# A change to a kernel

A Trainium2 kernel in raw Bass. Each change is traced through the code before it is run; then its result is given, and at the end why.

## The inputs

From the reference program:

~~~python
kernel_name = 'mk_prb_d1_jaxref_r8_3a6730'
~~~

The reference program's inputs, by name, type and shape:

~~~text
L0_attn_x: float32 [4, 512, 128]
L0_attn_Wqkv: float32 [128, 384]
L0_attn_Wout: float32 [128, 128]
L0_attn_head_scales: float32 [8]
L0_attn_head_dirs: float32 [8, 3]
L0_ffn_wqkv: float32 [2, 128, 1536]
L0_ffn_q_scale: float32 [2, 64]
L0_ffn_k_scale: float32 [2, 64]
L0_ffn_wo: float32 [2, 512, 128]
L0_ffn_ln_g: float32 [2, 128]
L0_ffn_ln_b: float32 [2, 128]
L0_ffn_w1: float32 [2, 128, 682]
L0_ffn_b1: float32 [2, 682]
L0_ffn_w2: float32 [2, 341, 128]
L0_ffn_b2: float32 [2, 128]
~~~

## The kernel

This version passes the check below. Parts that the changes do not touch are left out, as marked.

~~~python
from contextlib import ExitStack
import numpy as np
import concourse.bass as bass
from concourse import mybir
F32 = mybir.dt.float32
BF16 = mybir.dt.bfloat16
ALU = mybir.AluOpType
ACT = mybir.ActivationFunctionType
AX = mybir.AxisListType
P = 128
B, T, D = 4, 512, 128
NT = T // P
EPS = 1e-5
NEG = -1e30
MH, MD = 8, 16
GH = 4
TERMS = [(0, 0), (0, 1), (0, 2), (1, 0), (1, 1), (2, 0)]
KS = MD * len(TERMS)
KM = KS + 3
DEPTH, FH, FD, WIN = 2, 8, 64, 64
INNER = FH * FD
NP = FH // 2
HID = int(D * 4 * 2 / 3)
CH = [(c, min(P, HID - c)) for c in range(0, HID, P)]
QK_SCALE = 8.0
NB = 2
TURNS = B // NB
GROUPS = [(l, bb) for l in range(DEPTH) for bb in range(NB)]
TILES = [(l, bb, t) for l, bb in GROUPS for t in range(NT)]
NTL = len(TILES)
HELD, RING = 2, 5
def max_units(g):
    h = GH * g
    return ([([h + i], 3) for i in range(4)] + [([h + i], 2) for i in range(4)]
            + [([h, h + 1], 1), ([h + 2, h + 3], 1), ([h, h + 1, h + 2, h + 3], 0)])
def exp_units(g):
    h = GH * g
    return ([([h + i], 0) for i in range(4)] + [([h + i], 1) for i in range(4)]
            + [([h, h + 1], 2), ([h + 2, h + 3], 2), ([h, h + 1, h + 2, h + 3], 3)])
NPM = 8
NU = 11
UNITS_OF_J = [range(0, 4), range(4, 8), range(8, 10), range(10, 11)]
FIRST_FILL = 3
SLOT = (("ropeT", 1), ("pv", 2), ("tail", 0), ("fill", 0), ("score", 1), ("exp", 1), ("qkv", 0), ("sums", 0),
        ("fill", 1), ("norm", 0), ("tail", 1), ("weights", 1), ("rope", 0), ("wT", 1), ("fill", 2), ("tail", 2))
TAIL = (("wo", 2, 1), ("h2", 2, 1), ("mean", 2, 2), ("var", 3, 1), ("rstd", 3, 2), ("mlp", 4, 1))
FILL = (2, 3, 1)
LAST_FILL = 3
def fillers():
    out = []
    for bb in range(NB):
        out += [("mmax", bb, g, k) for g in range(2) for k in range(NU)] + [("mmaxT", bb)]
    for bb in range(NB):
        for g in range(2):
            out += [("mexp", bb, g, k) for k in range(6)] + [("mpv", bb, g, 0)]
            out += [("mexp", bb, g, k) for k in range(6, 10)] + [("mpv", bb, g, 1)]
            out += [("mexp", bb, g, 10), ("mpv", bb, g, 2), ("mpv", bb, g, 3), ("mden", bb, g)]
        out += [("mout", bb)]
    return out
def order():
    out = [("xT", 0), ("hT", 0, 0)]
    fill = fillers()
    late = {}
    for gi, (l, bb) in enumerate(GROUPS):
        for what, after, place in TAIL:
            at = NT * gi + NT - 1 + after, place
            late.setdefault(at, []).append((what, gi))
            if what == "mlp" and l + 1 < DEPTH:
                late[at].append(("hT", l + 1, bb))
    for s in range(NTL + 2):
        for what, i in SLOT:
            if what == "fill":
                if s >= FIRST_FILL:
                    out += fill[:FILL[i]]
                    del fill[:FILL[i]]
            elif what == "tail":
                out += late.pop((s, i), [])
            elif 0 <= s - i < NTL:
                out.append((what, s - i))
                if (what, s) == ("sums", 0):
                    out += [x for bb in range(1, NB) for x in (("xT", bb), ("hT", 0, bb))]
                if what == "norm" and s < NB:
                    out.append(("mqkv", s))
    for at in sorted(late):
        for step in late[at]:
            out += [step] + fill[:LAST_FILL]
            del fill[:LAST_FILL]
    return out + fill + [("yT", bb) for bb in range(NB)]
UNITS = {"xT": 1, "mqkv": 3, "qkv": 3, "ropeT": 2, "score": 2, "wT": 2, "pv": 1,
         "wo": 1, "mean": 1, "var": 1, "rstd": 1, "mlp": 2 * len(CH) + 1, "yT": 1, "mmax": 1, "mmaxT": 1,
         "mexp": 1, "mpv": 0, "hT": 0, "h2": 0, "sums": 0, "norm": 0, "rope": 0, "exp": 0, "weights": 0,
         "mden": 1, "mout": 1}
IDENT, MEAN, DEN, CAUS, CAUST, WIN1, WINE, WIN0 = range(8)
N_CONST = WIN0 + 1
def constants():
    m = np.zeros((N_CONST, P, P), np.float32)
    k, n = np.arange(P)[:, None], np.arange(P)[None, :]
    m[IDENT] = k == n
    m[MEAN] = 1.0 / D
    m[DEN] = k == 32 * (n // 32) + MD
    m[CAUS] = np.where(n <= k, 0.0, NEG)
    m[CAUST] = np.where(n >= k, 0.0, NEG)
    i = k % WIN
    win = np.where(np.where(n < WIN, n >= i, n - WIN <= i), 0.0, NEG)
    m[WIN1] = win
    m[WINE] = np.roll(win, WIN, axis=1)
    m[WIN0] = np.where(n < WIN, m[WINE], NEG)
    f = np.float32
    half = np.arange(0, FD, 2).astype(f)
    t = np.arange(T).astype(f)
    freqs = t[:, None] * (f(1.0) / f(10000.0) ** (half / f(FD)))[None, :]
    base = (half + f(0.4 * FD)) / f(1.4 * FD)
    scale = base[None, :] ** ((t - T // 2) / f(WIN // 2))[:, None]
    cos, sin, scale = (np.concatenate([a, a], 1).astype(f) for a in (np.cos(freqs), np.sin(freqs), scale))
    sin[:, :FD // 2] *= -1
    rope = np.stack([cos * scale * f(QK_SCALE), sin * scale * f(QK_SCALE), cos / scale, sin / scale]).astype(f)
    return m, rope
def build(nc, x, Wqkv, Wout, head_scales, head_dirs, wqkv, q_scale, k_scale, wo, ln_g, ln_b, w1, b1, w2, b2,
          consts, rope, out):
    steps = order()
    bank_of, before, nth, count, held, ring = {}, {}, {}, {}, [], []
    for st in steps:
        for i in range(UNITS[st[0]]):
            u = st + (i,)
            nth[u] = count.get(st[0], 0)
            count[st[0]] = nth[u] + 1
            turns, first, size = (held, 0, HELD) if st[0] == "qkv" and i < 2 else (ring, HELD, RING)
            bank_of[u] = first + len(turns) % size
            before[u] = turns[-size] if len(turns) >= size else None
            turns.append(u)
    with ExitStack() as ctx:
        def sb(name, shape, dt=F32):
            return ctx.enter_context(nc.sbuf_tensor(name, shape, dt))
        def sem(name):
            return ctx.enter_context(nc.semaphore(name))
        ps = ctx.enter_context(nc.psum_tensor("ps", [P, HELD + RING, 512], F32))
        spill = nc.dram_tensor("spill", (NB, 2, P, 3, T), BF16, kind="Internal").ap()
        acc = ctx.enter_context(nc.psum_tensor("acc", [P, 512], F32))
# ... lines 139 to 171 left out
        pm = sb("pm", [P, NPM, 512])
        oraw = sb("oraw", [P, 2, 512])
        mrec = sb("mrec", [P, 512])
        aT = sb("aT", [P, NB, T])
        sq = sb("sq", [P, 2 * FH, FD])
# ... lines 177 to 195 left out
        rl = sb("rl", [P, NT])
        wake = sb("wake", [P, 1])
        mhalf = sb("mhalf", [P, B * NT])
        gl = sb("gl", [P, len(CH), T])
        xn = pT[:, :, :, :, :].rearrange("p w c a i -> p (w c a i)").rearrange("p (b t d) -> p b t d", b=NB, t=NT)
# ... lines 201 to 208 left out
        NG, NCH = len(GROUPS), len(CH)
# ... lines 210 to 228 left out
        done = {k: sem("pe_" + k) for k in count}
        s_mpv = sem("pe_mpv")
        s_ln = sem("x_stats_of_turn")
        s_wake = sem("act_awake")
        s_xn = sem("x_normed")
        s_xT = sem("xT_ready")
# ... lines 235 to 248 left out
        s_pm = sem("main_exp")
        s_or = sem("main_o_raw")
        s_mrec = sem("main_recip")
        s_on = sem("main_o")
        s_aT = sem("main_result")
        s_sq = sem("win_squares")
# ... lines 255 to 284 left out
        def turn_ends(eng, go):
            eng.drain().then_inc(s_over, 1)
            eng.wait_ge(go, 1)
            eng.sem_clear(go)
        def bank(st, i):
            return ps[:, bank_of[st + (i,)], :]
        def last_read(u):
            kind, a, i = u[0], u[1], u[-1]
            if kind == "xT":
                return s_xT, a + 1
            if kind == "mqkv":
                return (s_re, 2 * a + i + 1) if i < 2 else (s_mv, a + 1)
            if kind == "qkv":
                return (s_qkn, 2 * a + i + 1) if i < 2 else (s_va, a + 1)
            if kind == "ropeT":
                return (s_bdq, 2 * a + 2) if i == 0 else (s_kT, a + 1)
            if kind == "score":
                return s_pw, NP * (2 * a + i + 1)
            if kind == "wT":
                return s_pT, 2 * a + i + 1
            if kind == "pv":
                return s_oT, a + 1
            if kind == "wo":
                return s_x1, a + 1
            if kind == "mean":
                return s_hc, a + 1
            if kind == "var":
                return s_vl, a + 1
            if kind == "rstd":
                return s_hu, a + 1
            if kind == "mlp":
                if i == 2 * NCH:
                    l, bb = GROUPS[a]
                    return (s_xT, NB * (l + 1) + bb + 1) if l + 1 < DEPTH else (s_y1, bb + 1)
                return (s_uu, NCH * a + i // 2 + 1) if i % 2 else (s_gl, NCH * a + i // 2 + 1)
            if kind == "mmax":
                return s_mmx, nth[u] + 1
            if kind == "mmaxT":
                return s_mmT, a + 1
            if kind == "mexp":
                return s_pm, nth[u] + 1
            if kind == "mden":
                return s_mrec, nth[u] + 1
            if kind == "mout":
                return s_aT, a + 1
            assert kind == "yT"
            return s_yo, a + 1
        def emptied(st, i):
            was = before[st + (i,)]
            return last_read(was) if was else (done[st[0]], 0)
        def filled(st, i):
            return done[st[0]], nth[st + (i,)] + 1
        def tile_of(n):
            l, bb, t = TILES[n]
            return l, bb, t, n // NT
        full_ch = HID // P
        c0, r = CH[-1]
        loads_first = [(cf[:, :, :], consts[0:CAUS].rearrange("c p n -> p c n")), (Wm[:, :], Wqkv)]
        loads_main = [
            (staged, consts[CAUS:N_CONST].rearrange("c p n -> p c n")),
            (dirs[:, :, :], head_dirs.rearrange("(a h) d -> a h d", a=1).to_broadcast([P, MH, 3])),
            (hsc[:, :], head_scales.rearrange("(a h) -> a h", a=1).to_broadcast([P, MH])),
        ]
        loads_rope = [
            (rp[:, :, :, :], rope.rearrange("r (t p) d -> p r t d", p=P)),
            (qs[:, :, 0, :], q_scale.rearrange("(a l) d -> a l d", a=1).to_broadcast([P, DEPTH, FD])),
            (qs[:, :, 1, :], k_scale.rearrange("(a l) d -> a l d", a=1).to_broadcast([P, DEPTH, FD])),
        ]
        loads_rest = [(Wf[:, l, :], wqkv[l]) for l in range(1, DEPTH)]
        loads_rest += [
            (Wo[:, :, :, :], wo.rearrange("l (c p) n -> p l c n", p=P)),
            (W1[:, :, :], w1.rearrange("l p n -> p l n")),
            (W2[0:r, :, full_ch, :], w2[:, c0:HID, :].rearrange("l p n -> p l n")),
        ]
        loads_rest += [(W2[:, l, 0:full_ch, :], w2[l, 0:c0, :].rearrange("(c p) n -> p c n", p=P))
                       for l in range(DEPTH)]
        for i, b in ((3, b1[:, 0:HID]), (3 + NCH, b1[:, HID:2 * HID])):
            for c in range(full_ch):
                loads_rest.append((col[:, :, i + c:i + c + 1],
                                   b[:, P * c:P * c + P].rearrange("l (p a) -> p l a", a=1)))
            loads_rest.append((col[0:r, :, i + full_ch:i + full_ch + 1],
                               b[:, c0:HID].rearrange("l (p a) -> p l a", a=1)))
        for i, a in ((0, ln_g), (1, ln_b), (2, b2)):
            loads_rest.append((col[:, :, i:i + 1], a.rearrange("l (p a) -> p l a", a=1)))
        for h in range(MH):
            g, i = h // GH, h % GH
            loads_rest.append((WoE[32 * i:32 * i + MD, g, :], Wout[MD * h:MD * h + MD, :]))
        two_ones = float(np.array([0x3F803F80], np.uint32).view(np.float32)[0])
        N_DSET, N_TAB, N_PSET = 8, 3 * DEPTH, 5
        def rope_tables(eng, l):
            for j, lo, hi, at in ((0, 0, FD, 0), (1, 0, 32, 32), (1, 32, FD, 0)):
                eng.tensor_tensor(
                    rt[:, l, :, :, :].rearrange("p (w j) t d -> p w j t d", j=2)[:, :, j, :, lo:hi],
                    rp.rearrange("p (w j) t d -> p w j t d", j=2)[:, :, j, :, lo:hi],
                    qs[:, l, :, at:at + hi - lo].rearrange("p w (a d) -> p w a d", a=1)
                    .to_broadcast([P, 2, NT, hi - lo]), ALU.mult).then_inc(s_tab, 1)
        block = ctx.enter_context(nc.Block())
        @block.sync
        def _(sp):
# ... lines 384 to 390 left out
            with sp.Fori(0, TURNS) as turn:
                for st in steps:
# ... lines 393 to 413 left out
                    elif kind == "qkv":
# ... lines 415 to 419 left out
                        if t + 1 < NT:
                            sp.wait_ge(done["pv"], max(0, n - NT + 2))
                            sp.dma_start(ve[WIN:P, t + 1, :, :], va[WIN:P, t, :, :]).then_inc(s_ve[t + 1], 16)
                    elif kind == "yT":
                        bb = st[1]
                        sp.wait_ge(s_yo, bb + 1)
# ... lines 426 to 434 left out
        def _(pool):
            pool.memset(WoE[:, :, :], 0.0).then_inc(s_wclr, 1)
            pool.memset(mhalf[:, :], -0.5).then_inc(s_pset, 1)
            pool.memset(hT[:, :, 0:1], 0.0).then_inc(s_pset, 1)
            pool.memset(kT[:, :, NT + 1, :], 0.0).then_inc(s_pset, 1)
# ... lines 440 to 443 left out
            for b in range(B):
                pool.wait_ge(s_vpe, b + 1)
                pool.tensor_tensor(rsx[:, b, :], vpe[:, b, :], mhalf[:, 0:NT], ALU.pow).then_inc(s_rsx, 1)
            pool.wait_ge(s_rope, 16 * len(loads_rope))
            for l in range(DEPTH):
# ... lines 449 to 455 left out
            with pool.Fori(0, TURNS) as turn:
                for st in steps:
                    kind = st[0]
                    if kind == "sums":
                        n = st[1]
                        for w in range(2):
                            hs = slice(FH * w, FH * w + FH)
                            pool.wait_ge(s_ssc, 2 * n + w + 1)
                            pool.tensor_tensor(rn[:, n % 2, hs], ssc[:, n % 2, hs], mhalf[:, 0:FH], ALU.pow)\
                                .then_inc(s_rn, 1)
                    elif kind == "norm":
                        n = st[1]
                        pool.wait_ge(s_tab, N_TAB)
                        l, bb, t, gi = tile_of(n)
                        for w in range(2):
                            pool.wait_ge(s_qkn, 2 * n + w + 1)
                            pool.wait_ge(s_qk, max(0, 2 * n + w - 1))
                            hs = slice(FH * w, FH * w + FH)
                            for hf in range(2):
                                lo, hi = 32 * hf, 32 * (1 - hf)
                                pool.tensor_tensor(
                                    rs[:, hs, lo:lo + 32], qkn[:, hs, hi:hi + 32],
                                    rt[:, l, 2 * w + 1, t:t + 1, lo:lo + 32].to_broadcast([P, FH, 32]),
                                    ALU.mult).then_inc(s_rs, 1)
                    elif kind == "rope":
                        n = st[1]
                        for w in range(2):
                            hs = slice(FH * w, FH * w + FH)
                            pool.wait_ge(s_rs, 4 * n + 2 * w + 2)
                            pool.wait_ge(s_rc, 2 * n + w + 1)
                            pool.tensor_tensor(qk[:, hs, :], qk[:, hs, :], rs[:, hs, :], ALU.add)\
                                .then_inc(s_qk, 1)
                    elif kind == "rstd":
                        gi = st[1]
                        pool.wait_ge(s_vl, gi + 1)
                        pool.wait_ge(done["rstd"], gi)
                        pool.tensor_tensor(rl[:, :], vl[:, :], mhalf[:, 0:NT], ALU.pow).then_inc(s_rl, 1)
                    elif kind == "mean":
                        gi = st[1]
                        bb = GROUPS[gi][1]
                        pool.wait_ge(s_hc, gi + 1)
                        pool.wait_ge(done["var"], gi)
                        pool.tensor_tensor(hq[:, :], hc[:, :], hc[:, :], ALU.mult).then_inc(s_hq, 1)
                    elif kind == "mden":
                        _, bb, g = st
                        k = 2 * bb + g
                        pool.wait_ge(s_mrec, k + 1)
                        pool.tensor_tensor(oraw[:, g, :], oraw[:, g, :], mrec[:, :], ALU.mult).then_inc(s_on, 1)
                turn_ends(pool, go_pool)
        @block.scalar
        def _(act):
            for b in range(NB):
                act.dma_start(xtok[:, b, :, :], x[b].rearrange("(t p) d -> p t d", p=P)).then_inc(s_x[b], 16)
            for dst, src in loads_main:
                act.dma_start(dst, src).then_inc(s_main, 16)
            for b in range(NB, B):
                act.dma_start(xtok[:, b, :, :], x[b].rearrange("(t p) d -> p t d", p=P)).then_inc(s_x[b], 16)
            for dst, src in loads_rope:
                act.dma_start(dst, src).then_inc(s_rope, 16)
            act.wait_ge(s_pset, N_PSET)
            act.wait_ge(s_bq0, 1)
            def shift(bb, s):
                act.activation(hT[0:64, bb, :], xT[0:64, bb, :], ACT.Copy).then_inc(s, 1)
                act.activation(hT[64:P, bb, 1:T], xT[64:P, bb, 0:T - 1], ACT.Copy).then_inc(s, 1)
            with act.Fori(0, TURNS) as turn:
                act.activation(wake[:, :], mhalf[:, 0:1], ACT.Exp).then_inc(s_wake, 1)
                for st in steps:
                    kind = st[0]
                    if kind == "hT":
                        l, bb = st[1:]
                        act.wait_ge(s_xT, NB * l + bb + 1)
                        if l:
                            act.wait_ge(s_hc, NB * (l - 1) + bb + 1)
                        shift(bb, s_hT)
                    elif kind == "h2":
                        gi = st[1]
                        bb = GROUPS[gi][1]
                        act.wait_ge(s_x1, gi + 1)
                        act.wait_ge(done["qkv"], 3 * NT * (gi + 1))
                        shift(bb, s_hs)
                    elif kind == "mqkv":
                        bb = st[1]
                        for w in range(2):
                            act.wait_ge(*filled(st, w))
                            src = bank(st, w)
                            act.activation(part[:, bb, w, 0, :], src, ACT.Copy).then_inc(s_p0, 1)
                        act.wait_ge(*filled(st, 2))
                        src = bank(st, 2)
                        act.activation(mv[:, bb, :, :, 0:MD],
                                           src.rearrange("p (t h d) -> p t h d", t=NT, h=MH), ACT.Copy)\
                                               .then_inc(s_mv, 1)
                    elif kind == "ropeT":
                        n = st[1]
                        l, bb, t, gi = tile_of(n)
                        act.wait_ge(*filled(st, 0))
                        src = bank(st, 0).rearrange("p (c w i) -> p c w i", c=NP, w=2)
                        act.wait_ge(done["score"], max(0, 2 * (n - 1)))
                        act.activation(bdq[0:64, n % 2, :, :, 0, :], src[0:64], ACT.Copy).then_inc(s_bdq, 1)
                        act.activation(bdq[64:P, n % 2, :, :, 1, :], src[64:P], ACT.Copy).then_inc(s_bdq, 1)
                        act.wait_ge(*filled(st, 1))
                        src = bank(st, 1)
                        act.wait_ge(done["score"], 2 * min(n, NT * gi))
# ... lines 558 to 560 left out
                    elif kind == "qkv":
                        n = st[1]
                        l, bb, t, gi = tile_of(n)
                        for w in range(2):
                            act.wait_ge(*filled(st, w))
                            src = bank(st, w)
                            act.wait_ge(s_ss, max(0, 2 * n + w - 1))
                            act.activation(sq[:, FH * w:FH * w + FH, :],
                                               src.rearrange("p (h d) -> p h d", h=FH), ACT.Square)\
                                                   .then_inc(s_sq, 1)
                        act.wait_ge(*filled(st, 2))
                        src = bank(st, 2)
                        act.wait_ge(done["pv"], max(0, n - NT + 1))
                        act.wait_ge(s_ve[t], 16 * (2 if t else 1) * gi)
                        if t + 1 < NT:
                            act.wait_ge(s_ve[t + 1], 16 * 2 * gi)
                        act.activation(va[:, t, :, 0:FD], src.rearrange("p (h d) -> p h d", h=FH),
                                           ACT.Copy).then_inc(s_va, 1)
                    elif kind == "exp":
                        n = st[1]
                        b = n % 2
                        act.wait_ge(done["wT"], 2 * n)
                        for w in range(2):
                            act.wait_ge(s_wmx, 2 * n + w + 1)
                            src = bank(("score", n), w)
                            for c in range(NP):
                                k = NP * w + c
                                act.activation(pw[:, w, c, :], src[:, P * c:P * c + P], ACT.Exp,
                                               bias=wmx[:, b, k:k + 1], accum_out=wsum[:, b, k:k + 1])\
                                    .then_inc(s_pw, 1)
                    elif kind == "wT":
                        n = st[1]
                        for w in range(2):
                            act.wait_ge(*filled(st, w))
                            src = bank(st, w)
                            act.wait_ge(done["pv"], n)
                            act.activation(pT[:, w, :, :, :],
                                           src.rearrange("p (c a i) -> p c a i", c=NP, a=2), ACT.Copy)\
                                .then_inc(s_pT, 1)
                    elif kind == "pv":
                        n = st[1]
                        l, bb, t, gi = tile_of(n)
                        act.wait_ge(*filled(st, 0))
                        src = bank(st, 0)
                        act.wait_ge(done["wo"], gi)
                        act.activation(oT[:, :, P * t:P * t + P],
                                       src.rearrange("p (c i) -> p c i", c=NP), ACT.Copy).then_inc(s_oT, 1)
                    elif kind == "mlp":
                        gi = st[1]
                        l, bb = GROUPS[gi]
                        act.wait_ge(s_rest, 16 * len(loads_rest))
                        for c, (c0, r) in enumerate(CH):
                            act.wait_ge(*filled(st, 2 * c))
                            src = bank(st, 2 * c)
                            act.wait_ge(done["mlp"], (2 * NCH + 1) * gi)
                            k = 3 + NCH + c
                            act.activation(gl[0:r, c, :], src[0:r], ACT.Gelu, bias=col[0:r, l, k:k + 1])\
                                .then_inc(s_gl, 1)
                    elif kind == "mexp":
                        _, bb, g, k = st
                        hs, J = exp_units(g)[k]
                        wd = len(hs) * (T - P * J)
                        act.wait_ge(*filled(st, 0))
                        src = bank(st, 0)
                        act.wait_ge(s_mpv, NT * (2 * bb + g) + (k >= NPM))
                        act.activation(pm[:, k % NPM, 0:wd], src[:, 0:wd], ACT.Exp).then_inc(s_pm, 1)
                    elif kind == "mmaxT":
                        bb = st[1]
                        act.wait_ge(*filled(st, 0))
                        src = bank(st, 0)[:, 0:P // 2].bitcast(BF16)
                        act.activation(mmT[:, bb, :], src, ACT.Copy).then_inc(s_mmT, 1)
                    elif kind == "mout":
                        bb = st[1]
                        act.wait_ge(*filled(st, 0))
                        src = bank(st, 0)
                        act.activation(aT[:, bb, :], src, ACT.Copy).then_inc(s_aT, 1)
                turn_ends(act, go_act)
        @block.vector
        def _(dve):
            dve.memset(bdq[:, :, :, :, :, :], 0.0).then_inc(s_bq0, 1)
            def x_stats(b):
                dve.wait_ge(s_x[b], 16)
                for t in range(NT):
                    dve.bn_stats(bst[:, b, t, :], xtok[:, b, t, :]).then_inc(s_st, 1)
                dve.wait_ge(s_st, NT * (b + 1))
                for t in range(NT):
                    dve.bn_aggr(bag[:, b, t, :], bst[:, b, t, :]).then_inc(s_ag, 1)
                dve.wait_ge(s_ag, NT * (b + 1))
                dve.tensor_scalar(vpe[:, b, :], bag[:, b, :, 1], EPS, None, ALU.add).then_inc(s_vpe, 1)
            for b in range(NB):
                x_stats(b)
            dve.wait_ge(s_first, 16 * len(loads_first))
            dve.wait_ge(s_main, 16 * len(loads_main))
            dve.tensor_copy(cb[:, 0:CAUS, :], cf[:, :, :]).then_inc(s_dset, 1)
            dve.tensor_copy(cb[:, CAUS:N_CONST, :], staged).then_inc(s_dset, 1)
            wk = Wm[:, D:2 * D].rearrange("p (h d) -> p h d", h=MH)
            wk2 = Wk2[:, :].rearrange("p (h d) -> p h d", h=MH)
            dve.tensor_tensor(wdot[:, :, :], wk[:, :, 0:3], dirs[:, :, :], ALU.mult).then_inc(s_dset, 1)
            dve.wait_ge(s_dset, 3)
# ... lines 660 to 672 left out
            def split(src, p0, rest_, p1, p2, s, n):
                dve.tensor_copy(p0, src).then_inc(s, 1)
                dve.wait_ge(s, n + 1)
                dve.tensor_tensor(rest_, src, p0, ALU.subtract).then_inc(s, 1)
                dve.wait_ge(s, n + 2)
                dve.tensor_copy(p1, rest_).then_inc(s, 1)
                dve.wait_ge(s, n + 3)
                dve.tensor_tensor(p2, rest_, p1, ALU.subtract).then_inc(s, 1)
            with dve.Fori(0, TURNS) as turn:
                for st in steps:
                    kind = st[0]
                    if kind == "xT":
# ... lines 685 to 691 left out
                        for t in range(NT):
                            dve.tensor_scalar(xn[:, bb, t, :], xtok[:, bass.ds(turn * NB + bb, 1), t, :],
                                              lnx[:, 0, bb, t:t + 1], lnx[:, 1, bb, t:t + 1],
                                              ALU.subtract, ALU.mult).then_inc(s_xn, 1)
                        dve.wait_ge(*filled(st, 0))
                        src = bank(st, 0)
                        dve.tensor_copy(xT[:, bb, :], src).then_inc(s_xT, 1)
                    elif kind == "mqkv":
                        bb = st[1]
                        for w in range(2):
                            i = 2 * bb + w
                            dve.wait_ge(*filled(st, w))
                            src = bank(st, w)
                            dve.wait_ge(s_p0, i + 1)
# ... lines 706 to 713 left out
                    elif kind == "sums":
                        n = st[1]
                        b = n % 2
                        for w in range(2):
                            hs = slice(FH * w, FH * w + FH)
                            dve.wait_ge(s_sq, 2 * n + w + 1)
                            dve.tensor_reduce(ss[:, b, hs], sq[:, hs, :], AX.X, ALU.add).then_inc(s_ss, 1)
# ... lines 721 to 723 left out
                    elif kind == "norm":
                        n = st[1]
                        b = n % 2
                        for w in range(2):
                            hs = slice(FH * w, FH * w + FH)
                            src = bank(("qkv", n), w).rearrange("p (h d) -> p h d", h=FH)
                            dve.wait_ge(s_rn, 2 * n + w + 1)
# ... lines 731 to 735 left out
                    elif kind == "rope":
# ... lines 737 to 739 left out
                        for w in range(2):
                            hs = slice(FH * w, FH * w + FH)
                            dve.wait_ge(s_qkn, 2 * n + w + 1)
                            dve.wait_ge(done["ropeT"], max(0, 2 * n + w - 1))
# ... lines 744 to 747 left out
                    elif kind == "score":
                        n = st[1]
                        b = n % 2
                        for w in range(2):
                            dve.wait_ge(*filled(st, w))
                            src = bank(st, w).rearrange("p (c j) -> p c j", c=NP)
                            dve.wait_ge(s_pw, max(0, 2 * NP * (n - 1)))
                            dve.tensor_reduce(wmx[:, b, NP * w:NP * w + NP], src, AX.X, ALU.max,
                                              negate=True).then_inc(s_wmx, 1)
                    elif kind == "weights":
                        n = st[1]
                        b = n % 2
                        for w in range(2):
                            ks = slice(NP * w, NP * w + NP)
                            dve.wait_ge(s_pw, NP * (2 * n + w + 1))
                            dve.wait_ge(s_wn, max(0, 2 * n + w - 3))
                            dve.reciprocal(wrec[:, b, ks], wsum[:, b, ks]).then_inc(s_wrec, 1)
                            dve.wait_ge(s_wrec, 2 * n + w + 1)
                            dve.tensor_tensor(
# ... lines 767 to 769 left out
                    elif kind == "wo":
                        gi = st[1]
                        l, bb = GROUPS[gi]
                        dve.wait_ge(*filled(st, 0))
                        src = bank(st, 0)
                        dve.wait_ge(s_hT, 2 * (NB * l + bb) + 2)
                        dve.wait_ge(done["mqkv"], 3 * NB)
                        dve.tensor_tensor(xT[:, bb, :], src, xT[:, bb, :], ALU.add).then_inc(s_x1, 1)
                    elif kind == "mean":
                        gi = st[1]
                        bb = GROUPS[gi][1]
                        dve.wait_ge(*filled(st, 0))
                        src = bank(st, 0)
                        dve.wait_ge(done["mlp"], (2 * NCH + 1) * gi)
                        dve.tensor_tensor(hc[:, :], hT[:, bb, :], src, ALU.subtract).then_inc(s_hc, 1)
                    elif kind == "var":
                        gi = st[1]
                        dve.wait_ge(*filled(st, 0))
                        src = bank(st, 0)
                        dve.wait_ge(s_rl, gi)
                        dve.tensor_scalar(vl[:, :], src[:, 0:NT], EPS, None, ALU.add).then_inc(s_vl, 1)
                    elif kind == "rstd":
                        gi = st[1]
                        l, bb = GROUPS[gi]
                        dve.wait_ge(*filled(st, 0))
                        src = bank(st, 0)
                        dve.wait_ge(s_hq, gi + 1)
                        dve.wait_ge(s_rest, 16 * len(loads_rest))
                        dve.tensor_tensor(hc[:, :], hc[:, :], src, ALU.mult).then_inc(s_hu, 1)
                        dve.wait_ge(s_hu, gi + 1)
                        dve.tensor_scalar(hc[:, :], hc[:, :], col[:, l, 0:1], col[:, l, 1:2],
                                          ALU.mult, ALU.add).then_inc(s_hn, 1)
                    elif kind == "mlp":
                        gi = st[1]
                        l, bb = GROUPS[gi]
                        for c, (c0, r) in enumerate(CH):
                            dve.wait_ge(*filled(st, 2 * c + 1))
                            src = bank(st, 2 * c + 1)
                            dve.wait_ge(s_gl, NCH * gi + c + 1)
                            dve.scalar_tensor_tensor(out=gl[0:r, c, :], in0=src[0:r],
                                                         scalar=col[0:r, l, 3 + c:4 + c], in1=gl[0:r, c, :],
                                                         op0=ALU.add, op1=ALU.mult).then_inc(s_uu, 1)
                        dve.wait_ge(*filled(st, 2 * NCH))
                        src = bank(st, 2 * NCH)
                        dve.wait_ge(s_hs, 2 * gi + 2)
                        dve.scalar_tensor_tensor(out=xT[:, bb, :], in0=src, scalar=col[:, l, 2:3],
                                                     in1=xT[:, bb, :], op0=ALU.add, op1=ALU.add)\
                                                         .then_inc(s_xT if l + 1 < DEPTH else s_y1, 1)
                    elif kind == "mmax":
                        _, bb, g, k = st
                        hs, I = max_units(g)[k]
                        wd = P * (I + 1)
                        dve.wait_ge(*filled(st, 0))
                        src = bank(st, 0)[:, 0:len(hs) * wd].rearrange("p (h j) -> p h j", j=wd)
                        dve.tensor_reduce(mmx[:, bb, I, hs[0]:hs[-1] + 1], src, AX.X, ALU.max,
                                              negate=True).then_inc(s_mmx, 1)
                    elif kind == "mmaxT":
                        bb = st[1]
                        dve.wait_ge(s_mmx, 2 * NU * (bb + 1))
                        k = NT * MH
                        split(mmx[:, bb, :, :].rearrange("p i h -> p (i h)"), mm3[:, bb, 0:k],
                              mmr[:, bb, :], mm3[:, bb, k:2 * k], mm3[:, bb, 2 * k:3 * k], s_mm, 4 * bb)
                    elif kind == "mden":
                        _, bb, g = st
                        k = 2 * bb + g
                        dve.wait_ge(s_mpv, NT * (k + 1))
                        dve.wait_ge(s_on, k)
                        dve.wait_ge(done["mout"], bb)
                        dve.tensor_copy(oraw[:, g, :], acc[:, :]).then_inc(s_or, 1)
                        dve.wait_ge(*filled(st, 0))
                        src = bank(st, 0)
                        dve.reciprocal(mrec[:, :], src).then_inc(s_mrec, 1)
                    elif kind == "yT":
                        bb = st[1]
                        dve.wait_ge(s_aT, bb + 1)
                        dve.wait_ge(s_y1, bb + 1)
                        dve.tensor_tensor(aT[:, bb, :], xT[:, bb, :], aT[:, bb, :], ALU.add).then_inc(s_yT, 1)
                        dve.wait_ge(*filled(st, 0))
                        src = bank(st, 0)
                        dve.tensor_tensor(yo[:, bb, :, :].rearrange("p t d -> p (t d)"), src,
                                              xtok[:, bass.ds(turn * NB + bb, 1), :, :]
                                              .rearrange("p b t d -> p (b t d)"), ALU.add)\
                                                  .then_inc(s_yo, 1)
                turn_ends(dve, go_dve)
        @block.tensor
        def _(pe):
            pe.wait_ge(s_dset, N_DSET)
            def mm(o, a, b, start=True, stop=True):
                return pe.matmul(o, a, b, start=start, stop=stop)
            with pe.Fori(0, TURNS) as turn:
                for st in steps:
                    kind = st[0]
                    if kind == "xT":
                        bb = st[1]
                        pe.wait_ge(*emptied(st, 0))
                        o = bank(st, 0)
                        pe.wait_ge(s_xn, NT * (bb + 1))
                        for t in range(NT):
                            i = pe.transpose(o[:, P * t:P * t + P], xn[:, bb, t, :], identf)
                        i.then_inc(done[kind], 1)
                    elif kind == "mqkv":
                        bb = st[1]
                        pe.wait_ge(s_xT, bb + 1)
                        pe.wait_ge(*emptied(st, 0))
                        mm(bank(st, 0), Wm[:, 0:D], xT[:, bb, :]).then_inc(done[kind], 1)
                        pe.wait_ge(*emptied(st, 1))
                        mm(bank(st, 1), Wk2[:, :], xT[:, bb, :]).then_inc(done[kind], 1)
                        pe.wait_ge(*emptied(st, 2))
                        o = bank(st, 2)
                        for t in range(NT):
                            i = mm(o[:, P * t:P * t + P], xT[:, bb, P * t:P * t + P], Wm[:, 2 * D:3 * D])
                        i.then_inc(done[kind], 1)
# ... lines 882 to 905 left out
                    elif kind == "score":
# ... lines 907 to 910 left out
                        for w in range(2):
                            pe.wait_ge(*emptied(st, w))
                            o = bank(st, w)
                            m = WIN1 if w else (WINE if t else WIN0)
                            mm(o, identb, cb[:, m:m + 1, :].to_broadcast([P, NP, P]), True, False)
                            other = NT + 1 if w else NT
                            for c in range(NP):
                                i = mm(o[:, P * c:P * c + P].rearrange("p (b j) -> p b j", b=2),
# ... lines 919 to 930 left out
                    elif kind == "pv":
# ... lines 932 to 934 left out
                        pe.wait_ge(s_va, n + 1)
                        pe.wait_ge(s_ve[t], 16 * (2 if t else 1) * (gi + 1))
                        pe.wait_ge(*emptied(st, 0))
                        o = bank(st, 0)
# ... lines 939 to 970 left out
                    elif kind == "rstd":
# ... lines 972 to 977 left out
                        i.then_inc(done[kind], 1)
                    elif kind == "mlp":
                        gi = st[1]
                        l, bb = GROUPS[gi]
# ... lines 982 to 1006 left out
                    elif kind == "mmaxT":
# ... lines 1008 to 1011 left out
                        pe.transpose(o[:, 0:P // 2].bitcast(BF16), mm3[:, bb, :], identb)\
                            .then_inc(done[kind], 1)
                    elif kind == "mexp":
                        _, bb, g, k = st
                        hs, J = exp_units(g)[k]
# ... lines 1017 to 1025 left out
                        i.then_inc(done[kind], 1)
                    elif kind == "mpv":
                        _, bb, g, J = st
                        wd = T - P * J
                        n = 2 * bb + g
                        pe.wait_ge(s_mv, bb + 1)
                        if J == 0:
                            pe.wait_ge(s_or, n)
                        for k in UNITS_OF_J[J]:
                            pe.wait_ge(s_pm, NU * n + k + 1)
                        for k in UNITS_OF_J[J]:
                            for j, h in enumerate(exp_units(g)[k][0]):
                                p0 = 32 * (h % GH)
                                i = mm(acc[p0:p0 + 32, P * J:T], mv[:, bb, J, h, :],
                                       pm[:, k % NPM, wd * j:wd * (j + 1)], J == 0, J == NT - 1)
                        i.then_inc(s_mpv, 1)
                    elif kind == "mden":
                        _, bb, g = st
                        pe.wait_ge(*emptied(st, 0))
                        o = bank(st, 0)
                        pe.wait_ge(s_or, 2 * bb + g + 1)
                        mm(o, cf[:, DEN, :], oraw[:, g, :]).then_inc(done[kind], 1)
                    elif kind == "mout":
                        bb = st[1]
                        pe.wait_ge(*emptied(st, 0))
                        o = bank(st, 0)
                        pe.wait_ge(s_on, 2 * bb + 2)
                        pe.wait_ge(s_rest, 16 * len(loads_rest))
                        for g in range(2):
                            i = mm(o, WoE[:, g, :], oraw[:, g, :], g == 0, g == 1)
                        i.then_inc(done[kind], 1)
                    elif kind == "yT":
                        bb = st[1]
                        pe.wait_ge(*emptied(st, 0))
# ... lines 1060 to 1065 left out
_INS = ["L0_attn_x", "L0_attn_Wqkv", "L0_attn_Wout", "L0_attn_head_scales", "L0_attn_head_dirs", "L0_ffn_wqkv",
        "L0_ffn_q_scale", "L0_ffn_k_scale", "L0_ffn_wo", "L0_ffn_ln_g", "L0_ffn_ln_b", "L0_ffn_w1", "L0_ffn_b1",
        "L0_ffn_w2", "L0_ffn_b2"]
def kernel(**inputs):
# ... lines 1070 to 1076 left out
    for name, a in given:
        arrays[f"in_{name}_dram"] = a
        args.append(nc.dram_tensor(f"in_{name}_dram", a.shape, _mybir.dt.from_np(a.dtype),
                                   kind="ExternalInput").ap())
    args.append(nc.dram_tensor("out_0_dram", (B, T, D), _mybir.dt.float32, kind="ExternalOutput").ap())
# ... lines 1082 to 1085 left out
~~~

## The check

Each version is built for the chip and then run in the instruction-level simulator with its race detector on. The run must end, and the outputs must be finite and agree with the reference within bounds. A version can fail by a data race, a semaphore race, a deadlock, NaN or inf, wrong values, a read of memory that it has not written, or a refusal by the build. The simulator fills memory that was never written with NaN and refuses most reads of bytes that still belong to an earlier tile.

## Change 1, to the kernel above

~~~diff
--- before.py
+++ after.py
@@ -50,13 +50,20 @@
     out = []
     for bb in range(NB):
         out += [("mmax", bb, g, k) for g in range(2) for k in range(NU)] + [("mmaxT", bb)]
+    end = []
     for bb in range(NB):
         for g in range(2):
-            out += [("mexp", bb, g, k) for k in range(6)] + [("mpv", bb, g, 0)]
-            out += [("mexp", bb, g, k) for k in range(6, 10)] + [("mpv", bb, g, 1)]
-            out += [("mexp", bb, g, 10), ("mpv", bb, g, 2), ("mpv", bb, g, 3), ("mden", bb, g)]
-        out += [("mout", bb)]
-    return out
+            for k in range(6):
+                out += [("mexp", bb, g, k)]
+                if k in (1, 5):
+                    out += end[:1]
+                    del end[:1]
+            out += [("mpv", bb, g, 0)] + [("mexp", bb, g, k) for k in range(6, 10)] + [("mpv", bb, g, 1)]
+            out += end + [("mexp", bb, g, 10), ("mpv", bb, g, 2), ("mpv", bb, g, 3), ("mcopy", bb, g)]
+            end = [("mden", bb, g), ("mscale", bb, g)]
+            if g:
+                end += [("mout", bb)]
+    return out + end
 def order():
     out = [("xT", 0), ("hT", 0, 0)]
     fill = fillers()
@@ -83,12 +90,18 @@
                     out.append(("mqkv", s))
     for at in sorted(late):
         for step in late[at]:
-            out += [step] + fill[:LAST_FILL]
-            del fill[:LAST_FILL]
-    return out + fill + [("yT", bb) for bb in range(NB)]
+            if step[0] == "mlp":
+                out += fill[:-1] + [("yT", bb) for bb in range(NB - 1)]
+                del fill[:-1]
+                out.append(step)
+            else:
+                out += [step] + fill[:LAST_FILL]
+                del fill[:LAST_FILL]
+    return out + fill + [("yT", NB - 1)]
 UNITS = {"xT": 1, "mqkv": 3, "qkv": 3, "ropeT": 2, "score": 2, "wT": 2, "pv": 1,
          "wo": 1, "mean": 1, "var": 1, "rstd": 1, "mlp": 2 * len(CH) + 1, "yT": 1, "mmax": 1, "mmaxT": 1,
          "mexp": 1, "mpv": 0, "hT": 0, "h2": 0, "sums": 0, "norm": 0, "rope": 0, "exp": 0, "weights": 0,
+         "mcopy": 0, "mscale": 0,
          "mden": 1, "mout": 1}
 IDENT, MEAN, DEN, CAUS, CAUST, WIN1, WINE, WIN0 = range(8)
 N_CONST = WIN0 + 1
@@ -496,7 +509,7 @@
                         pool.wait_ge(s_hc, gi + 1)
                         pool.wait_ge(done["var"], gi)
                         pool.tensor_tensor(hq[:, :], hc[:, :], hc[:, :], ALU.mult).then_inc(s_hq, 1)
-                    elif kind == "mden":
+                    elif kind == "mscale":
                         _, bb, g = st
                         k = 2 * bb + g
                         pool.wait_ge(s_mrec, k + 1)
@@ -616,6 +629,8 @@
                             k = 3 + NCH + c
                             act.activation(gl[0:r, c, :], src[0:r], ACT.Gelu, bias=col[0:r, l, k:k + 1])\
                                 .then_inc(s_gl, 1)
+                        act.wait_ge(s_wake, gi + 1)
+                        act.activation(wake[:, :], mhalf[:, 0:1], ACT.Exp).then_inc(s_wake, 1)
                     elif kind == "mexp":
                         _, bb, g, k = st
                         hs, J = exp_units(g)[k]
@@ -829,15 +844,18 @@
                         k = NT * MH
                         split(mmx[:, bb, :, :].rearrange("p i h -> p (i h)"), mm3[:, bb, 0:k],
                               mmr[:, bb, :], mm3[:, bb, k:2 * k], mm3[:, bb, 2 * k:3 * k], s_mm, 4 * bb)
+                    elif kind == "mcopy":
+                        _, bb, g = st
+                        k = 2 * bb + g
+                        dve.wait_ge(s_mpv, NT * (k + 1))
+                        dve.wait_ge(done["mout"], bb)
+                        dve.tensor_copy(oraw[:, g, :], acc[:, :]).then_inc(s_or, 1)
                     elif kind == "mden":
                         _, bb, g = st
                         k = 2 * bb + g
-                        dve.wait_ge(s_mpv, NT * (k + 1))
-                        dve.wait_ge(s_on, k)
-                        dve.wait_ge(done["mout"], bb)
-                        dve.tensor_copy(oraw[:, g, :], acc[:, :]).then_inc(s_or, 1)
                         dve.wait_ge(*filled(st, 0))
                         src = bank(st, 0)
+                        dve.wait_ge(s_on, k)
                         dve.reciprocal(mrec[:, :], src).then_inc(s_mrec, 1)
                     elif kind == "yT":
                         bb = st[1]
~~~

### Trace

1. Hunks in order.
 - `fillers()`: `("mden", bb, g)` becomes `mcopy`, `mden` and `mscale`. The last two, with `mout` after g = 1, are held in `end` and placed inside the next head group's `mexp` run.
 - `order()`: a left-over `mlp` step is preceded by all fillers but the last and by `yT` 0. The last filler and `yT` 1 follow it.
 - `UNITS`: two names with 0 PSUM units.
 - Pool: the `oraw` by `mrec` product moves to `mscale` (`s_mrec`, `s_on`).
 - ACT: an Exp on `wake` after each `mlp` (`s_wake`).
 - DVE: the `acc` to `oraw` copy goes to `mcopy` (`s_mpv`, `done["mout"]`, `s_or`). `mden` keeps the reciprocal into `mrec`, with the `s_on` wait now after `filled`.

2. The filler list by hand, with n = 2*bb+g.
 - n = 0: `end` is empty, so 11 `mexp`, 4 `mpv` and `mcopy`, 16 steps.
 - n = 1: `end = [mden 0, mscale 0]`. `mden 0` follows k = 1, `mscale 0` follows k = 5, and `out += end` adds nothing.
 - n = 2: `end = [mden 1, mscale 1, mout 0]`. The first two land after k = 1 and k = 5. `out += end` puts `mout 0` after `mpv` J = 1, ahead of `mcopy 2`.
 - n = 3: `mden 2`, `mscale 2`. `return out + end` then adds `mden 3`, `mscale 3`, `mout 1`.
 - `end` is reassigned after each group, so the undeleted remainder of n = 2 is not emitted twice. Total 46 + 4*16 + 4*2 + 2 = 120 steps.

3. Does the tail of `order()` run out of fillers or put `yT` too early? The loop runs s = 0..17 and takes 6 fillers for each s = 3..17, which is 90. Group 3 has base 15: `wo`, `h2` and `mean` fall at 17, `var` at (18,1), `rstd` at (18,2), `mlp` at (19,1). Only those last three stay in `late`. `var` and `rstd` take 3 each, so 24 remain. Then come 23 fillers, `yT 0`, `mlp 3`, `mout 1`, `yT 1`. The mlp of groups 0 to 2 (at 7, 11, 15) is emitted inside the loop, so the new branch runs once.

4. `yT 0` now precedes `mlp 3`. DVE waits `s_aT >= 1`, fed by ACT in `mout 0`, which is among the 23 or earlier. It also waits `s_y1 >= 1`, fed by DVE in `mlp 2` at s = 15. The other increment of `s_y1`, in `mlp 3`, comes later on DVE than this wait, so it cannot meet it. `yT 0` reads `xT[:, 0, :]` and `aT[:, 0, :]`, while `mlp 3` (bb = 1) writes `xT[:, 1, :]` and `mout 1` writes `aT[:, 1, :]`. The slices are disjoint. The definition of `yo`, and any view it shares, is left out (lines 201 to 208 or earlier), so overlap with `gl` or `hc` cannot be excluded from print.

5. PSUM banks. `bank_of` and `before` are rebuilt from the new list. A cycle would need a ring unit read many steps later. `mexp`, `mmax`, `mden`, `mout`, `yT` and `mlp` are read in their own step, and `score` in `exp`, the next entry of `SLOT`. The seven `mlp` units over a ring of 5 need unit 0 empty for unit 5, and `s_gl` gives that in the same step. `mcopy` and `mscale` have 0 units, never enter `count`, and no line asks for `done["mcopy"]`. `mden` units are numbered 0..3 in order, as are the `s_mrec` increments.

6. `acc` overwritten before it is copied? `mpv` n, J = 0 waits `s_or >= n`, and `mcopy n-1` makes that increment earlier in the list. `mcopy` waits `s_mpv >= 4*(n+1)`, all four J of its own group. For n = 1: PE waits `s_or >= 1`, DVE waits `s_mpv >= 8`. Reader and writer of the bank alternate. The Trainium skill's PSUM page says that two engines in one bank and quadrant collide; these two waits keep PE and DVE apart.

7. `oraw`. `mcopy 0` and `mcopy 1` write halves 0 and 1. PE `mden` waits `s_or >= 2*bb+g+1`. Pool scales in place after `s_mrec >= k+1`, which follows `filled(mden)`, so the matmul has finished reading. `mout` waits `s_on >= 2*bb+2`. The second use is the risk: `mcopy 2` overwrites half 0 while head group 1 is only just being normalised. Its wait `done["mout"] >= 1` needs `mout 0`, which read both halves, and `mout 0` precedes it in the list (step 2). `mcopy 3` has the same wait. No overwrite is early and no wait points forward.

8. `mrec`. The removed block took `s_on >= k` away from the copy and kept it before the reciprocal. Is `mscale k-1` ahead of `mden k`? `mscale 0` follows k = 5 of n = 1; `mden 1` follows k = 1 of n = 2. For the last pair, `mscale 2` lies in n = 3 and `mden 3` at its end. So `s_on` reaches k before the new value is written, and Pool has finished reading. The copy does not touch `mrec`, so losing that wait costs nothing; its own hazard on `oraw` is step 7.

9. `pm` slots. `mexp` n waits `s_mpv >= 4n`, plus one for k >= 8. Units 8, 9, 10 reuse slots 0, 1, 2, which `mpv` J = 0 read (units 0..3). `mpv` J = 0 is still placed before k = 6. The inserted steps change neither order.

10. `wake`. The turn starts with one Exp, `s_wake` 1. After `mlp` gi the wait is `gi + 1` and the count becomes `gi + 2`: 1, 2, 3, 4 waited, 5 at the end. Each write waits for the one before, all on ACT. The operands are the ones the first Exp already uses, `wake` and `mhalf[:, 0:1]`, and `mhalf` was covered by `s_pset`. In the second turn `s_wake >= 1` orders anything only if the counter was cleared. A per-turn clear of it would belong to the sync engine's left-out lines (426 to 434). `s_wake` is declared after `done`, between `s_ln` ("x_stats_of_turn") and `s_xn`, in a run of counters that restart each turn (`s_xn`, `s_xT`). That points to a clear but does not prove it. If uncleared, the `s_wake` wait in `mlp 0` of turn 1 would not itself order its Exp against the turn's first Exp.

11. Table contents: Exp after Gelu writes only `wake`, which no printed line reads, so values are unaffected. The Trainium skill's ScalarE page says the compiler places a table load before each activation that needs one, so the next Gelu or Exp still gets its own set.

12. Cross-engine hang. Every engine walks the same `steps`, and the changed waits between engines name increments of the same or an earlier step, among them `mcopy` on `mpv` and on the previous `mout`, `mscale` on `mden`, `mden` on `mcopy` and on the previous `mscale`, `mout` on `mscale`, `yT` on `mout` and `mlp`. For `mout 1` after `mlp 3`, PE waits `s_on >= 4`, and `mscale 3` is the last of the 23. `yT 1` then finds `s_aT` 2 and `s_y1` 2.

13. Weighing. No printed line gives a fault. The riskiest new access is the rewrite of `oraw[:, g, :]` by `mcopy`, closed by `dve.wait_ge(done["mout"], bb)` with `mout 0` placed ahead of it. What is open lies in unseen lines: the clear of `s_wake` between turns and the storage of `yo`. An overlap of `yo` with `gl` or `hc` would likely show as a data race. The forecast is a pass.

Verdict before the run: it passes the check (chance of passing: 82 in 100).

### Result

The version passed the check.

## Why change 1 passed

A near version deadlocked:

~~~text
DeadlockException: Deadlock detected!
simulate(): machine quiescent with 5 timeline(s) still parked — deadlock:
  Core 0: PE waits for DVE, DVE waits for PE.
  The program has branches, so an instruction said to be still to come may never run.
  Core 0: PE is stuck at I-3812 (EventSemaphore, just before kernel.py:868): main_recip (Sem167) is 1 and must be >= 2. DVE I-2324 (Reciprocal, kernel.py:851) adds 1 on each pass of its loop, and DVE is stuck in that loop at I-2326; 7 more instructions would add to it.
[cut]
~~~

From that version to this one (the hunks that bear on the fault; 3 others are left out):

~~~diff
--- before.py
+++ after.py
@@ -55,9 +55,11 @@
         for g in range(2):
             for k in range(6):
-                out += [("mexp", bb, g, k)] + end[:1]
-                del end[:1]
+                out += [("mexp", bb, g, k)]
+                if k in (1, 5):
+                    out += end[:1]
+                    del end[:1]
             out += [("mpv", bb, g, 0)] + [("mexp", bb, g, k) for k in range(6, 10)] + [("mpv", bb, g, 1)]
             out += end + [("mexp", bb, g, 10), ("mpv", bb, g, 2), ("mpv", bb, g, 3), ("mcopy", bb, g)]
-            end = [("mden", bb, g), ("mrec", bb, g, 0), ("mrec", bb, g, 1), ("mscale", bb, g)]
+            end = [("mden", bb, g), ("mscale", bb, g)]
             if g:
                 end += [("mout", bb)]
@@ -331,5 +338,5 @@
                 return s_pm, nth[u] + 1
             if kind == "mden":
-                return s_mrec, 2 * nth[u] + 2
+                return s_mrec, nth[u] + 1
             if kind == "mout":
                 return s_aT, a + 1
@@ -842,12 +851,11 @@
                         dve.wait_ge(done["mout"], bb)
                         dve.tensor_copy(oraw[:, g, :], acc[:, :]).then_inc(s_or, 1)
-                    elif kind == "mrec":
-                        _, bb, g, half = st
+                    elif kind == "mden":
+                        _, bb, g = st
                         k = 2 * bb + g
-                        cols = slice(T // 2 * half, T // 2 * (half + 1))
-                        dve.wait_ge(*filled(("mden", bb, g), 0))
-                        src = bank(("mden", bb, g), 0)
+                        dve.wait_ge(*filled(st, 0))
+                        src = bank(st, 0)
                         dve.wait_ge(s_on, k)
-                        dve.reciprocal(mrec[:, cols], src[:, cols]).then_inc(s_mrec, 1)
+                        dve.reciprocal(mrec[:, :], src).then_inc(s_mrec, 1)
                     elif kind == "yT":
                         bb = st[1]
~~~

It could most easily have broken over a PSUM ring bank held across other steps. `before[u] = turns[-size]` with `RING` 5 makes PE wait, before the fifth ring unit after a fill, for that fill's last read. Here DVE's `mden` step itself runs `dve.reciprocal(mrec[:, :], src)`, and `last_read` asks for `nth[u] + 1`, so the bank is freed within its own step.

The near version split that read into two steps, `mrec` halves 0 and 1, each behind another `mexp`, and asked for `2 * nth[u] + 2`. Counting its list, `mden 0` falls in the second fill of s = 13. The next ring units are a `mexp`, `wo`, two of `wT`, and `mean` of group 2: the fifth. Half 0 is placed before `mean`, half 1 only in s = 14. PE therefore waits for `s_mrec` to reach 2 before filling `mean`, while DVE, past half 0, waits for `mean` to be filled.

The message fits: `main_recip` "is 1 and must be >= 2", with DVE stuck two ids past the Reciprocal. It does not name `mean`; that comes from the count. The deciding rule is the code's own ring.

On a chip. No chip run of this version is shown, and a pass in the simulator leaves that open.

The trace in hindsight. Step 5 decided it: a cycle needs "a ring unit read many steps later", and it lists `mden` among the units read in their own step. That is exactly what the near version lacked.

The 120 fillers, the 24 left before `mlp 3`, the seven `mlp` units and the five increments of `s_wake` recount correctly.

Steps 4 and 10 left doubts resting on left-out lines: the storage of `yo`, and the clear of `s_wake` between turns, which step 10 inferred from where the semaphore is declared. The pass reports no race from either in the simulator. The lines that settle them are still not printed.

To carry over. When a read of a ring PSUM bank is moved or split into later steps, count the ring units issued between the fill and its last read; if the ring's size is reached first, check whether the reader must wait on that later fill.
